# A change to a kernel

A Trainium2 kernel in Tile for eight cores. Each change is traced through the code before it is run; then its result is given, and at the end why.

## The inputs

From the reference program:

~~~python
kernel_name = 'mk_cond_resid_d4_seqx_r8_10d49c'
~~~

The reference program's inputs, by name, type and shape, before any split over the cores:

~~~text
x: bfloat16 [128, 32, 128]
cond_8: bfloat16 [128, 8]
L0_cond_skill_gate: bfloat16 [8, 128, 512]
L0_cond_skill_up: bfloat16 [8, 128, 512]
L0_cond_skill_down: bfloat16 [8, 512, 128]
L0_cond_shared_gate: bfloat16 [128, 512]
L0_cond_shared_up: bfloat16 [128, 512]
L0_cond_shared_down: bfloat16 [512, 128]
L1_cond_W_base: bfloat16 [128, 128]
L1_cond_b_base: bfloat16 [128]
L1_cond_As: bfloat16 [8, 16, 128]
L1_cond_Bs: bfloat16 [8, 128, 16]
L2_cond_weight: bfloat16 [8, 128, 128]
L2_cond_mask: bfloat16 [128, 128]
L2_cond_bias: bfloat16 [128]
L3_cond_W_up: bfloat16 [8, 256, 128]
L3_cond_b_up: bfloat16 [8, 256]
L3_cond_W_gate: bfloat16 [8, 256, 128]
L3_cond_b_gate: bfloat16 [8, 256]
L3_cond_W_down: bfloat16 [8, 128, 256]
L3_cond_b_down: bfloat16 [8, 128]
~~~

## The kernel

This version passes the check below.

~~~python
import concourse.bass as bass
from concourse.libnrt import CoreAddress, get_dma_mask_from_physical, logical_to_physical_core_id
from concourse import mybir
from concourse.dve_ops import TENSOR_MUL_SAT
BF = mybir.dt.bfloat16
F32 = mybir.dt.float32
AF = mybir.ActivationFunctionType
OP = mybir.AluOpType
AX = mybir.AxisListType
ET = mybir.EngineType
E, B = 8, 16
GROUPS = [(0, 3), (3, 4), (7, 4), (11, 3), (14, 2)]
A8 = ("core_a", "core_b", "hbm")
def input_shard_spec():
    return {"x": (A8, None, None), "cond_8": (A8, None), "L3_cond_W_up": (A8, None, None),
            "L3_cond_W_gate": (A8, None, None), "L3_cond_W_down": (A8, None, None)}
def kernel(tc, ins, outs):
    nc = tc.nc
    with tc.sbuf_pool(name="sb", bufs=1) as sb, tc.sbuf_pool(name="wk", bufs=3) as wk, \
            tc.psum_pool(name="ps", bufs=1) as ps:
        body(tc, nc, ins, outs, sb, wk, ps)
def body(tc, nc, ins, outs, sb, wk, ps):
    pe, act, dve, pool, sp = nc.tensor, nc.scalar, nc.vector, nc.gpsimd, nc.sync
    def T(name, shape, dt=BF):
        return sb.tile(shape, dt, name=name)
    def P(name, shape, tag, dt=F32):
        return ps.tile(shape, dt, name=name, tag=tag, bufs={"pg": 3, "pu": 3, "sel": 2}[tag])
    def mm(out, lhsT, rhs, start=True, stop=True, **k):
        pe.matmul(out=out, lhsT=lhsT, rhs=rhs, start=start, stop=stop, **k)
    outer = tc.manual_schedule(engines={ET.PE, ET.SP})
    outer.__enter__()
    region = tc.manual_schedule(engines={ET.DVE, ET.Activation, ET.Pool})
    region.__enter__()
    cond = T("cond", [B, E])
    sp.dma_start(out=cond[:], in_=ins["cond_8"][:, :])
    x = T("x", [128, 4, 128])
    sp.dma_start(out=x[:], in_=ins["x"][:, :, :].rearrange("b (q j) d -> (b q) j d", j=4))
    act.preload_act_table(AF.Gelu_apprx_tanh)
    wb, as_, bs = T("wb", [128, 128]), T("as", [128, 128]), T("bs", [128, E, 16])
    gw, uw, dw = [], [], []
    for n in range(E + 1):
        gw.append(T(f"gw{n}", [128, 512]))
        uw.append(T(f"uw{n}", [128, 512]))
        dw.append(T(f"dw{n}", [128, 4, 128]))
    loads = {}
    def load_expert(n):
        g, u, d = [ins[f"L0_cond_shared_{k}"][:, :] if n == 0 else ins[f"L0_cond_skill_{k}"][n - 1] for k in ("gate", "up", "down")]
        loads["g", n] = sp.dma_start(out=gw[n][:], in_=g)
        loads["u", n] = sp.dma_start(out=uw[n][:], in_=u)
        sp.dma_start(out=dw[n][:], in_=d.rearrange("(p c) d -> p c d", c=4))
    w3u, w3g, w3d = T("w3u", [128, 2, 128]), T("w3g", [128, 2, 128]), T("w3d", [128, 256])
    w2, mk = T("w2", [128, 8, 128]), T("mk", [128, 128])
    sp.dma_start(out=w3u[:], in_=ins["L3_cond_W_up"][0].rearrange("(c h) d -> h c d", c=2))
    sp.dma_start(out=w3g[:], in_=ins["L3_cond_W_gate"][0].rearrange("(c h) d -> h c d", c=2))
    sp.dma_start(out=w3d[:], in_=ins["L3_cond_W_down"][0])
    sp.dma_start(out=bs[:], in_=ins["L1_cond_Bs"][:, :, :].rearrange("e o r -> o e r"))
    sp.dma_start(out=mk[:], in_=ins["L2_cond_mask"][:, :])
    bb, b2, bia = T("bb", [128, 1]), T("b2", [128, 1]), T("bia", [128, 640])
    dve.memset(bia[:], 0.0)
    load_expert(0)
    load_expert(1)
    for e in range(2, 4):
        load_expert(e)
    sp.dma_start(out=w2[:], in_=ins["L2_cond_weight"][:, :, :].rearrange("g (l o) t -> (g l) o t", l=16))
    for e in range(4, E + 1):
        load_expert(e)
    sp.dma_start(out=bb[:], in_=ins["L1_cond_b_base"][:].unsqueeze(1))
    sp.dma_start(out=b2[:], in_=ins["L2_cond_bias"][:].unsqueeze(1))
    sp.dma_start(out=bia[0:E, 0:256], in_=ins["L3_cond_b_up"][:, :])
    sp.dma_start(out=bia[0:E, 256:512], in_=ins["L3_cond_b_gate"][:, :])
    sp.dma_start(out=bia[0:E, 512:640], in_=ins["L3_cond_b_down"][:, :])
    wall, walld = T("wall", [128, 8, 512]), T("walld", [128, 8, 256])
    every = [T(f"every{g}", [16 * n, 8, 256]) for g, (_, n) in enumerate(GROUPS)]
    cctx = tc.collective(replica_groups=[list(range(8))], shared_outs=[wall[:], walld[:]] + [t[:] for t in every], sems=len(GROUPS) + 2)
    cc = cctx.__enter__()
    warm, ones = T("warm", [128, 128]), T("ones", [128, 512])
    dve.memset(warm[:], 0.0)
    pwarm = P("pwarm", [128, 512], "sel")
    def keep_warm(n):
        for _ in range(n):
            mm(pwarm[:], warm[:], warm[:].unsqueeze(1).broadcast_to([128, 4, 128]))
    keep_warm(6)
    ident, identf = T("ident", [128, 128]), T("identf", [B, B], F32)
    pool.memset(ident[:], 0.0)
    pool.affine_select(out=ident[:], in_=ident[:], compare_op=OP.not_equal, fill=1.0, base=0, pattern=[[-1, 128]], channel_multiplier=1)
    tri = T("tri", [B, B])
    pool.memset(tri[:], 32.0)
    pool.affine_select(out=tri[:], in_=tri[:], compare_op=OP.is_ge, fill=0.0, base=0, pattern=[[1, B]], channel_multiplier=-1)
    iot = T("iot", [B, E], F32)
    pool.iota(iot[:], pattern=[[1, E]], base=0, channel_multiplier=0, allow_small_or_imprecise_dtypes=True)
    base = T("base", [1, E])
    pool.iota(base[:], pattern=[[512, E]], base=-32, channel_multiplier=0, allow_small_or_imprecise_dtypes=True)
    one, c32 = T("one", [1, B]), T("c32", [B, 1])
    pool.memset(one[:], 1.0)
    pool.memset(c32[:], 32.0)
    idw = T("idw", [B, 2, B], F32)
    for k in range(2):
        pool.tensor_scalar(out=idw[:, k], in0=ident[0:B, 0:B], scalar1=512.0 / (k + 1), scalar2=None, op0=OP.mult)
    pool.tensor_copy(out=identf[:], in_=ident[0:B, 0:B])
    xs = T("xs", [128, E, 512])
    pool.memset(xs[:, :, 0:32], 0.0)
    crep = T("crep", [B, E, 16])
    pool.tensor_copy(out=crep[:], in_=cond[:].unsqueeze(2).broadcast_to([B, E, 16]))
    pool.dma_start(out=wb[:], in_=ins["L1_cond_W_base"][:, :])
    pool.dma_start(out=as_[:], in_=ins["L1_cond_As"][:, :, :].rearrange("e r c -> (e r) c"))
    dl, ohtok = T("dl", [128, 16], F32), T("ohtok", [128, B, 32])
    dve.memset(ohtok[:], 0.0)
    dve.memset(ones[:], 1.0)
    dve.tensor_reduce(out=dl[:], in_=ident[:].rearrange("p (e l) -> p l e", e=E), axis=AX.X, op=OP.add)
    mx, mi = T("mx", [B, E]), T("mi", [B, E], mybir.dt.uint32)
    dve.max(out=mx[:], in_=cond[:])
    dve.max_index(out=mi[:], in_max=mx[:], in_values=cond[:])
    df, th, w12 = T("df", [B, 1], F32), T("th", [B, 1], F32), T("w12", [B, 2], F32)
    mif = T("mif", [B, 2], F32)
    dve.tensor_copy(out=mif[:], in_=mi[:, 0:2])
    dve.tensor_tensor(out=df[:], in0=mx[:, 0:1], in1=mx[:, 1:2], op=OP.subtract)
    oh = T("oh", [B, 2, E])
    dve.tensor_tensor(out=oh[:], in0=iot[:].unsqueeze(1).broadcast_to([B, 2, E]), in1=mif[:].unsqueeze(2).broadcast_to([B, 2, E]), op=OP.is_equal)
    act.activation(out=th[:], in_=df[:], func=AF.Tanh, scale=0.5)
    i16 = ident[0:B, 0:B]
    pcum = P("pcum", [B, E], "sel")
    mm(pcum[:], one[:], base[:], stop=False)
    mm(pcum[:], tri[:], oh[:, 0], start=False, stop=False)
    mm(pcum[:], tri[:], oh[:, 1], start=False)
    xt = T("xt", [128, 512])
    pxt = P("pxt", [128, 4, 128], "pg", BF)
    for j in range(4):
        pe.transpose(out=pxt[:, j], in_=x[:, j, :], identity=ident[:])
    pyc = P("pyc", [128, B], "pu")
    mm(pyc[:], crep[:].rearrange("b e l -> b (e l)"), i16)
    yc, yb, yc2 = T("yc", [128, B], F32), T("yb", [128, 16, B]), T("yc2", [128, B], F32)
    act.copy(out=xt[:].rearrange("p (q j) -> p j q", j=4), in_=pxt[:])
    act.copy(out=yc[:], in_=pyc[:])
    posf, junk = T("posf", [B, 2], F32), T("junk", [B, 2, E], F32)
    for k in range(2):
        dve.scalar_tensor_tensor(out=junk[:, k], in0=pcum[:], scalar=1.0, in1=oh[:, k], op0=OP.mult, op1=OP.mult, accum_out=posf[:, k:k + 1])
    prow = P("prow", [1, 72], "sel")
    mm(prow[:, 40:72], mif[:, 0:1], idw[:].rearrange("p k b -> p (k b)"))
    mm(prow[:, 32:40], c32[:], oh[:, 0], stop=False)
    mm(prow[:, 32:40], c32[:], oh[:, 1], start=False)
    for k in range(2):
        mm(prow[:, B * k:B * k + B], posf[:, k:k + 1], identf[:])
    dve.tensor_scalar(out=w12[:, 0:1], in0=th[:], scalar1=0.5, scalar2=0.5, op0=OP.mult, op1=OP.add)
    dve.tensor_scalar(out=w12[:, 1:2], in0=th[:], scalar1=-0.5, scalar2=0.5, op0=OP.mult, op1=OP.add)
    whl = T("whl", [B, 2, 2])
    dve.tensor_copy(out=whl[:, 0], in_=w12[:])
    dve.tensor_tensor(out=whl[:, 1], in0=w12[:], in1=whl[:, 0], op=OP.subtract)
    idx = T("idx", [1, 72], mybir.dt.int32)
    dve.tensor_copy(out=idx[:, 0:32], in_=prow[:, 0:32])
    dve.tensor_scalar(out=idx[:, 32:40], in0=prow[:, 32:40], scalar1=32.0, scalar2=None, op0=OP.max)
    dve.tensor_copy(out=idx[:, 40:72], in_=prow[:, 40:72])
    pw = P("pw", [128, 3, B], "sel")
    for k in range(2):
        for q in range(2):
            mm(pw[:, k], whl[:, q, k:k + 1].broadcast_to([B, 128]), i16, start=q == 0, stop=q == 1)
    mm(pw[0:E, 2], oh[:, 0], i16)
    p3 = P("p3", [128, 8, 128], "pu", BF)
    for c in range(2):
        pe.transpose(out=p3[:, c], in_=w3u[:, c], identity=ident[:])
        pe.transpose(out=p3[:, 2 + c], in_=w3g[:, c], identity=ident[:])
        pe.transpose(out=p3[:, 4 + c], in_=w3d[:, 128 * c:128 * c + 128], identity=ident[:])
    pe.transpose(out=p3[:, 6], in_=bs[:].rearrange("p e r -> p (e r)"), identity=ident[:])
    pe.transpose(out=p3[:, 7], in_=mk[:], identity=ident[:])
    mine3, mine3d, bsT, mkt = T("mine3", [128, 512]), T("mine3d", [128, 256]), T("bsT", [128, 128]), T("mkt", [128, 16, 8])
    act.copy(out=mine3[:], in_=p3[:, 0:4])
    act.copy(out=bsT[:], in_=p3[:, 6])
    def regs(engine, lo, hi, top):
        return nc.values_load_multi_w_load_instructions(idx[0:1, lo:hi], engines=[engine], min_val=0, max_val=top,
                                                        skip_runtime_bounds_check_because="slots and counts are computed above and bounded by 8 regions of 512 columns")[1]
    posv, posa, posp = regs(ET.DVE, 0, 32, 4064), regs(ET.Activation, 0, 32, 4064), regs(ET.Pool, 0, 32, 4064)
    region.__exit__(None, None, None)
    xsf = xs[:].rearrange("p e n -> p (e n)")
    moves = []
    for j in range(32):
        k, b = divmod(j, B)
        src = xt[:, 32 * b:32 * b + 32]
        n = (0, 2, 0, 1, 2, 0, 1, 2, 0, 0, 2)[j % 11]
        m = (dve.tensor_copy, act.copy, pool.tensor_copy)[n](out=xsf[:, bass.ds((posv, posa, posp)[n][j], 32)], in_=src)
        for o in moves:
            tc.declare_no_dep(m.ins, o.ins, reason="no two slots overlap")
        moves.append(m)
    region = tc.manual_schedule(engines={ET.DVE, ET.Activation, ET.Pool})
    region.__enter__()
    pool.tensor_tensor(out=wb[:], in0=wb[:], in1=ident[:], op=OP.add)
    pool.tensor_scalar(out=yc2[:], in0=yc[:], scalar1=2.0, scalar2=None, op0=OP.mult)
    pool.tensor_tensor(out=yb[:], in0=yc[:].unsqueeze(1).broadcast_to([128, 16, B]), in1=dl[:].unsqueeze(2).broadcast_to([128, 16, B]), op=OP.mult)
    bbf = T("bbf", [128, 2], F32)
    shp = {}
    def shapes(nm, et, eng):
        n = regs(et, 32, 40, 512)
        shp[nm] = [eng.shape_register(e) for e in range(E)]
        for h in range(2):
            eng.move_shape(shp[nm][4 * h:4 * h + 4], [[(1, v)] for v in n[4 * h:4 * h + 4]])
    shapes("pe", ET.PE, pe)
    dve.tensor_copy(out=mine3d[:], in_=p3[:, 4:6])
    dve.tensor_copy(out=mkt[:].rearrange("p l o -> p (l o)"), in_=p3[:, 7])
    shapes("dve", ET.DVE, dve)
    bsy = T("bsy", [128, B, 128])
    for q in range(4):
        pool.tensor_tensor(out=bsy[:, 4 * q:4 * q + 4], in0=bsT[:].unsqueeze(1).broadcast_to([128, 4, 128]),
                           in1=yc2[:, 4 * q:4 * q + 4].unsqueeze(2).broadcast_to([128, 4, 128]), op=OP.mult)
    cc.remote_dma_broadcast_einops(wall[:], mine3[:], remote_sem=cc.sems[-1], repeat="R p f -> S p R f")
    tc.add_manual_dep(cc.last_trigger.ins, loads["u", 3].ins.name, mybir.DependencyInfo(mybir.DependencyClass.Sync, mybir.DependencyReason.DATA), reason="weights that are used earlier come first")
    wk12, xb = T("wk12", [128, 2, B], F32), T("xb", [128, 512])
    m2t, lt = T("m2t", [128, B, 16, 8]), T("lt", [128, B, 128])
    pieces = {}
    def l_piece(q):
        p = pieces["l", q] = P("pl", [128, 4, 128], "sel")
        mm(p[:], wb[:], ident[:].unsqueeze(1).broadcast_to([128, 4, 128]), stop=False)
        mm(p[:], as_[:], bsy[:, 4 * q:4 * q + 4], start=False)
    def l_out(q):
        act.copy(out=lt[:, 4 * q:4 * q + 4], in_=pieces["l", q][:])
    def m2_piece(q):
        p = pieces["m", q] = P("psel", [128, 2, 16, B], "sel")
        for k in range(2):
            mm(p[:, k], w2[:, 2 * q + k, :], yb[:])
    def m2_out(q):
        dve.tensor_tensor(out=m2t[:, :, :, 2 * q:2 * q + 2].rearrange("p b l o -> p o l b"), in0=pieces["m", q][:],
                          in1=mkt[:, :, 2 * q:2 * q + 2].rearrange("p l o -> p o l").unsqueeze(3).broadcast_to([128, 2, 16, B]), op=OP.mult)
    wsu, wsd = [T(f"wsu{b}", [128, 512]) for b in range(B)], [T(f"wsd{b}", [128, 256]) for b in range(B)]
    ei = {}
    def ws_begin():
        cc.wait_inc(cc.sems[-1], 16, acquire=[wall[:]])
        ei[0], ei[1] = regs(ET.Pool, 40, 56, 3584), regs(ET.DVE, 40, 56, 3584)
    def wsd_begin():
        cc.wait_inc(cc.sems[-2], 16, acquire=[walld[:]])
        ei[2] = regs(ET.Pool, 56, 72, 1792)
    def ws(b):
        on_dve = b % 4 == 3
        (dve if on_dve else pool).tensor_copy(out=wsu[b][:], in_=wall[:].rearrange("p r f -> p (r f)")[:, bass.ds(ei[on_dve][b], 512)])
    def wsd_copy(b):
        on_dve = False
        (dve if on_dve else pool).tensor_copy(out=wsd[b][:], in_=walld[:].rearrange("p r f -> p (r f)")[:, bass.ds(ei[2 + on_dve][b], 256)])
    def send_d():
        cc.remote_dma_broadcast_einops(walld[:], mine3d[:], remote_sem=cc.sems[-2], repeat="R p f -> S p R f")
        tc.add_manual_dep(cc.last_trigger.ins, loads["g", E - 1].ins.name, mybir.DependencyInfo(mybir.DependencyClass.Sync, mybir.DependencyReason.DATA), reason="the experts' weights come first")
    ohs = T("ohs", [E, B])
    def small_out():
        act.copy(out=wk12[:], in_=pw[:, 0:2])
        act.copy(out=ohs[:], in_=pw[0:E, 2])
        pool.tensor_copy(out=ohtok[0:E], in_=ohs[:].unsqueeze(2).broadcast_to([E, B, 32]))
    def small_late():
        pool.tensor_copy(out=bbf[:, 0:1], in_=bb[:])
        pool.tensor_copy(out=bbf[:, 1:2], in_=b2[:])
    ys = T("ys", [128, E * 512])
    hx, py, pgs, pus, ges = {}, {}, {}, {}, {}
    def down(i):
        n, c = divmod(i, 4)
        if c == 0:
            py[n] = P("py", [128, 512], "sel")
            if n == 0:
                mm(py[0][:], ident[:], xt[:], stop=False)
        if n == 0:
            mm(py[0][:], dw[0][:, c, :], hx.pop(i)[:], start=False, stop=c == 3)
            return
        r = shp["pe"][n - 1]
        mm(py[n][:].shape_from_register(r), dw[n][:, c, :], hx.pop(i)[:].shape_from_register(r), start=c == 0, stop=c == 3)
    def y_out(n):
        if n == 0:
            act.copy(out=xb[:], in_=py[0][:])
            return
        d, a, y = shp["dve"][n - 1], shp["act"][n - 1], ys[:, 512 * (n - 1):512 * n]
        if n == E:
            dve.custom_op(TENSOR_MUL_SAT, out=y.shape_from_register(d), in0=ones[:].shape_from_register(d), in1=py[n][:].shape_from_register(d), s0=3.3e38, s1=-3.3e38)
        else:
            act.activation(out=y.shape_from_register(a), in_=py[n][:].shape_from_register(a), func=AF.Copy)
    def first(w, p, i):
        n, c = divmod(i, 4)
        if n == 0:
            return mm(p[:], w[0][:, c::4], xt[:])
        r = shp["pe"][n - 1]
        g = pe.matmul(out=p[:].shape_from_register(r), lhsT=w[n][:, c::4], rhs=xs[:, n - 1].shape_from_register(r), start=True, stop=True)
        if i == 4 and w is gw:
            for m in moves:
                tc.add_manual_dep(g.ins, m.ins.name, mybir.DependencyInfo(mybir.DependencyClass.Sync, mybir.DependencyReason.DATA), reason="all slots are filled")
    def gate(i):
        pgs[i] = P("pg", [128, 512], "pg")
        first(gw, pgs[i], i)
    def up(i):
        pus[i] = P("pu", [128, 512], "pu")
        first(uw, pus[i], i)
    def gelu(i):
        ges[i] = wk.tile([128, 512], BF, name="gx", bufs=8)
        if i < 4:
            act.activation(out=ges[i][:], in_=pgs.pop(i)[:], func=AF.Gelu_apprx_tanh)
        else:
            a = shp["act"][i // 4 - 1]
            act.activation(out=ges[i][:].shape_from_register(a), in_=pgs.pop(i)[:].shape_from_register(a), func=AF.Gelu_apprx_tanh)
        if i == 3:
            shapes("act", ET.Activation, act)
    def prod(i):
        hx[i] = wk.tile([128, 512], BF, name="hx", bufs=12)
        if i < 4:
            dve.tensor_tensor(out=hx[i][:], in0=ges.pop(i)[:], in1=pus.pop(i)[:], op=OP.mult)
        else:
            d = shp["dve"][i // 4 - 1]
            dve.custom_op(TENSOR_MUL_SAT, out=hx[i][:].shape_from_register(d), in0=ges.pop(i)[:].shape_from_register(d),
                          in1=pus.pop(i)[:].shape_from_register(d), s0=3.3e38, s1=-3.3e38)
    def ws_dve(q):
        if q == 0:
            ws_begin()
            for b in range(B):
                if b % 4 != 3:
                    ws(b)
            send_d()
            small_late()
        ws(4 * q + 3)
    kinds = {"g": gate, "u": up, "G": gelu, "H": prod, "d": down, "Y": y_out, "l": l_piece, "L": l_out, "m": m2_piece, "M": m2_out,
             "w": ws_dve, "s": lambda q: small_out()}
    script = ("g0 g1 g2 u0 s0 u1 G0 u2 G1 H0 g3 G2 g4 H1 G3 u3 g5 d0 H2 G4 G5 g6 g7 u4 g8 G6 H3 d1 G7 u5 G8 g9 d2 G9 H4 g10 g11 u6 H5 G10 d3 H6 G11 g12 u7 u8 Y0 l0 "
              "H7 H8 G12 g13 g14 u9 L0 u10 l1 H9 H10 G13 g15 G14 u11 d4 G15 u12 H11 u13 L1 d5 H12 d6 d7 u14 H13 Y1 u15 H14 l2 H15 m0 w0 L2 g16 g17 w1 M0 g18 G16 u16 "
              "u17 G17 u18 m1 G18 H16 g19 l3 H17 G19 M1 g20 g21 g22 L3 u19 u20 H18 m2 H19 G20 m3 G21 M2 G22 g23 u21 u22 G23 g24 g25 M3 G24 g26 G25 d8 d9 G26 g27 d10 "
              "H20 d11 G27 H21 Y2 d12 d13 u23 H22 d14 u24 H23 d15 u25 H24 Y3 d16 d17 u26 H25 g28 g29 g30 H26 u27 G28 d18 u28 G29 H27 d19 G30 u29 g31 H28 Y4 d20 d21 "
              "u30 H29 G31 d22 u31 H30 g32 g33 H31 g34 G32 d23 d24 G33 u32 u33 u34 G34 g35 H32 Y5 d25 d26 H33 G35 d27 u35 H34 Y6 d28 d29 H35 d30 d31 d32 Y7 d33 d34 "
              "d35 w2 Y8 w3")
    for w in script.split():
        kinds[w[0]](int(w[1:]))
    wsd_begin()
    act.preload_act_table(AF.Silu)
    n_g = len(GROUPS)
    pgu = [P(f"pgu{g}", [128, 4, 128], "pg") for g in range(3)]
    px2, px3, pd = (P(n, [128, B, 32], t) for n, t in (("px2", "pu"), ("px3", "pu"), ("pd", "sel")))
    pf = [P("pf0", [64, 4, 256], "sel", BF), P("pf1", [64, 4, 256], "pu", BF)]
    za, zb, x2, x3, od = (T(n, [128, B, 32]) for n in ("za", "zb", "x2", "x3", "od"))
    s3, h3 = ([T(f"{m}{g}", [128, 2, 32 * n]) for g, (_, n) in enumerate(GROUPS)] for m in ("s3_", "h3_"))
    mine = [T(f"mine{g}", [16 * n, 256]) for g, (_, n) in enumerate(GROUPS)]
    class Tail:
        def __init__(self, g):
            self.g, (self.b0, self.n) = g, GROUPS[g]
            self.bs = range(self.b0, self.b0 + self.n)
            self.s = slice(self.b0, self.b0 + self.n)
            self.pgu = pgu[g % 3][:, :, 0:32 * self.n]
            self.oh = ohtok[:, self.s].rearrange("p b n -> p (b n)")
        def zA(self):
            for b in self.bs:
                dve.scalar_tensor_tensor(out=za[:, b], in0=ys[:, bass.ds(posv[b], 32)], scalar=wk12[:, 0, b:b + 1], in1=xb[:, 32 * b:32 * b + 32], op0=OP.mult, op1=OP.add)
                pool.tensor_tensor(out=zb[:, b], in0=ys[:, bass.ds(posp[B + b], 32)], in1=wk12[:, 1, b:b + 1].broadcast_to([128, 32]), op=OP.mult)
        def bs_(self):
            for b in self.bs:
                mm(px2[:, b], lt[:, b], za[:, b], start=b == self.b0, stop=False, skip_group_check=True)
                mm(px2[:, b], lt[:, b], zb[:, b], start=False, stop=b == self.b0 + self.n - 1, skip_group_check=True)
        def x2(self):
            act.activation(out=x2[:, self.s], in_=px2[:, self.s], func=AF.Identity, bias=bbf[:, 0:1])
        def x3m(self):
            mm(px3[:, self.s], ident[:], x2[:, self.s], stop=False, skip_group_check=True)
            for b in self.bs:
                mm(px3[:, b], m2t[:, b].rearrange("p l o -> p (l o)"), x2[:, b], start=False, stop=b == self.b0 + self.n - 1, skip_group_check=True)
        def x3(self):
            act.activation(out=x3[:, self.s], in_=px3[:, self.s], func=AF.Identity, bias=bbf[:, 1:2])
        def bias(self):
            for c in range(4):
                mm(self.pgu[:, c], bia[:, 128 * c:128 * c + 128], self.oh, start=c == 0, stop=False, skip_group_check=True)
        def up(self):
            for c in range(4):
                for j, b in enumerate(self.bs):
                    mm(self.pgu[:, c, 32 * j:32 * j + 32], wsu[b][:, 128 * c:128 * c + 128], x3[:, b], start=False, stop=c == 3 and j == self.n - 1, skip_group_check=True)
        def silu(self):
            act.activation(out=s3[self.g][:], in_=self.pgu[:, 0:2], func=AF.Silu)
        def h(self):
            dve.tensor_tensor(out=h3[self.g][:], in0=s3[self.g][:], in1=self.pgu[:, 2:4], op=OP.mult)
        def down(self):
            mm(pd[:, self.s], ident[:], x3[:, self.s], start=True, stop=False, skip_group_check=True)
            mm(pd[:, self.s], bia[:, 512:640], self.oh, start=False, stop=False, skip_group_check=True)
            for j, b in enumerate(self.bs):
                for c in range(2):
                    mm(pd[:, b], wsd[b][:, 128 * c:128 * c + 128], h3[self.g][:, c, 32 * j:32 * j + 32], start=False, stop=j == self.n - 1 and c == 1, skip_group_check=True)
        def od(self):
            dve.tensor_copy(out=od[:, self.s], in_=pd[:, self.s])
        def pf(self):
            for t in range(2):
                pe.transpose(out=pf[self.g // 4][0:16 * self.n, self.g % 4, 128 * t:128 * t + 128], in_=od[:, self.s].rearrange("p b n -> p (b n)")[:, t::2], identity=ident[:])
        def mine(self):
            act.copy(out=mine[self.g][:], in_=pf[self.g // 4][0:16 * self.n, self.g % 4])
    groups = [Tail(g) for g in range(n_g)]
    order = [("zA", 0), ("bias", 0), ("bias", 1), ("zA", 1), ("bias", 2), ("bs_", 0), ("zA", 2), ("x2", 0), ("bs_", 1), ("zA", 3), ("x3m", 0),
             ("x2", 1), ("zA", 4), ("x3", 0), ("bs_", 2), ("x3m", 1), ("x2", 2), ("up", 0), ("x3", 1), ("bs_", 3), ("silu", 0), ("up", 1),
             ("x2", 3), ("h", 0), ("x3m", 2), ("bs_", 4), ("silu", 1), ("down", 0), ("x3", 2), ("bias", 3), ("h", 1), ("x2", 4), ("up", 2),
             ("od", 0), ("x3m", 3), ("down", 1), ("silu", 2), ("x3", 3), ("pf", 0), ("h", 2), ("bias", 4), ("mine", 0), ("up", 3), ("od", 1),
             ("x3m", 4), ("down", 2), ("silu", 3), ("x3", 4), ("pf", 1), ("h", 3), ("up", 4), ("od", 2), ("mine", 1), ("silu", 4),
             ("down", 3), ("pf", 2), ("h", 4), ("od", 3), ("mine", 2), ("down", 4), ("pf", 3), ("od", 4), ("mine", 3), ("pf", 4), ("mine", 4)]
    seen = 0
    for f, g in order:
        if f == "zA":
            seen += 1
        getattr(groups[g], f)()
        if f == "zA" and seen == n_g:
            for b in range(B):
                wsd_copy(b)
    region.__exit__(None, None, None)
    outer.__exit__(None, None, None)
    o = outs[0][:, :, :].rearrange("(r b) (n t) d -> b n r (t d)", r=8, t=2)
    for arm in tc.SwitchCoreId([ET.Pool, ET.SP], n=128):
        chip = arm.logical - arm.logical % 8
        phys = [logical_to_physical_core_id(chip + r, arm.node_id_4) for r in range(8)]
        me, peer = phys[arm.logical % 8], CoreAddress.from_physical(phys[0])
        mask = get_dma_mask_from_physical(me, phys[0])
        for g in range(n_g):
            cc.remote_dma(every[g][:, arm.logical % 8], mine[g][:], remote_sem=cc.sems[g], pid=peer.pnc, routing_id=peer.rid, dma_engine_mask=mask)
        if arm.logical % 8 == 0:
            total = sum(bin(get_dma_mask_from_physical(p, phys[0])).count("1") for p in phys)
            for g, (b0, n) in enumerate(GROUPS):
                cc.wait_inc(cc.sems[g], total, acquire=[every[g][:]])
                sp.dma_start(out=o[b0:b0 + n].rearrange("b n r f -> (b n) r f"), in_=every[g][:])
    cctx.__exit__(None, None, None)
~~~

## The check

Each version is built for the chip and then run in the instruction-level simulator with its race detector on. The run must end, and the outputs must be finite and agree with the reference within bounds. A version can fail by a data race, a semaphore race, a deadlock, NaN or inf, wrong values, a read of memory that it has not written, or a refusal by the build. The simulator fills memory that was never written with NaN and refuses most reads of bytes that still belong to an earlier tile. Tile gives a tile its slot at its first write; tiles of one tag take their slots in the order in which the code first writes them, while other ready work may be reordered; a deadlock over slots is found when the kernel is built. The race detector takes semaphore waits and drains, with what follows from them, as order. Queue order serves between TensorE's matmuls and transposes, except in the row-tile case below; on another engine it does not order a compute instruction's write after an earlier compute instruction's read, whatever the distance. It also counts as data races, when nothing orders them, two engines on one PSUM bank and 32-partition quadrant, reads included; two matmuls from different row tiles of one tiling mode into one bank and quadrant; and two Pool instructions in which different Q7 cores both read or both write the same 16 partitions, the cores being counted from each operand's start partition. A wait on an engine's compute instruction covers its earlier compute instructions. Most reads of SBUF or PSUM bytes last written under another tensor's name are refused, padding included.

## Change 1, to the kernel above

~~~diff
--- before.py
+++ after.py
@@ -9,7 +9,7 @@
 AX = mybir.AxisListType
 ET = mybir.EngineType
 E, B = 8, 16
-GROUPS = [(0, 3), (3, 4), (7, 4), (11, 3), (14, 2)]
+GROUPS = [(0, 4), (4, 4), (8, 4), (12, 3), (15, 1)]
 A8 = ("core_a", "core_b", "hbm")
 def input_shard_spec():
     return {"x": (A8, None, None), "cond_8": (A8, None), "L3_cond_W_up": (A8, None, None),
@@ -280,7 +280,7 @@
         pus[i] = P("pu", [128, 512], "pu")
         first(uw, pus[i], i)
     def gelu(i):
-        ges[i] = wk.tile([128, 512], BF, name="gx", bufs=8)
+        ges[i] = wk.tile([128, 512], BF, name="gx", bufs=10)
         if i < 4:
             act.activation(out=ges[i][:], in_=pgs.pop(i)[:], func=AF.Gelu_apprx_tanh)
         else:
@@ -289,7 +289,7 @@
         if i == 3:
             shapes("act", ET.Activation, act)
     def prod(i):
-        hx[i] = wk.tile([128, 512], BF, name="hx", bufs=12)
+        hx[i] = wk.tile([128, 512], BF, name="hx", bufs=16)
         if i < 4:
             dve.tensor_tensor(out=hx[i][:], in0=ges.pop(i)[:], in1=pus.pop(i)[:], op=OP.mult)
         else:
@@ -307,85 +307,98 @@
         ws(4 * q + 3)
     kinds = {"g": gate, "u": up, "G": gelu, "H": prod, "d": down, "Y": y_out, "l": l_piece, "L": l_out, "m": m2_piece, "M": m2_out,
              "w": ws_dve, "s": lambda q: small_out()}
-    script = ("g0 g1 g2 u0 s0 u1 G0 u2 G1 H0 g3 G2 g4 H1 G3 u3 g5 d0 H2 G4 G5 g6 g7 u4 g8 G6 H3 d1 G7 u5 G8 g9 d2 G9 H4 g10 g11 u6 H5 G10 d3 H6 G11 g12 u7 u8 Y0 l0 "
-              "H7 H8 G12 g13 g14 u9 L0 u10 l1 H9 H10 G13 g15 G14 u11 d4 G15 u12 H11 u13 L1 d5 H12 d6 d7 u14 H13 Y1 u15 H14 l2 H15 m0 w0 L2 g16 g17 w1 M0 g18 G16 u16 "
-              "u17 G17 u18 m1 G18 H16 g19 l3 H17 G19 M1 g20 g21 g22 L3 u19 u20 H18 m2 H19 G20 m3 G21 M2 G22 g23 u21 u22 G23 g24 g25 M3 G24 g26 G25 d8 d9 G26 g27 d10 "
-              "H20 d11 G27 H21 Y2 d12 d13 u23 H22 d14 u24 H23 d15 u25 H24 Y3 d16 d17 u26 H25 g28 g29 g30 H26 u27 G28 d18 u28 G29 H27 d19 G30 u29 g31 H28 Y4 d20 d21 "
-              "u30 H29 G31 d22 u31 H30 g32 g33 H31 g34 G32 d23 d24 G33 u32 u33 u34 G34 g35 H32 Y5 d25 d26 H33 G35 d27 u35 H34 Y6 d28 d29 H35 d30 d31 d32 Y7 d33 d34 "
-              "d35 w2 Y8 w3")
+    script = ("g0 g1 g2 u0 G0 u1 G1 u2 H0 G2 g3 H1 g4 s0 u3 G3 g5 d0 H2 G4 G5 g6 u4 g7 H3 d1 G6 G7 g8 u5 d2 G8 H4 g9 H5 u6 g10 G9 d3 H6 G10 u7 g11 u8 l0 H7 Y0 H8 G11 "
+              "g12 u9 L0 g13 u10 H9 m0 H10 g14 u11 G12 u12 M0 G13 l1 G14 H11 g15 g16 L1 H12 u13 g17 d4 H13 d5 u14 d6 u15 H14 G15 d7 u16 G16 m1 H15 G17 g18 H16 Y1 g19 "
+              "u17 G18 u18 M1 l2 G19 H17 u19 L2 H18 m2 H19 M2 m3 g20 g21 g22 M3 u20 G20 u21 u22 G21 l3 G22 H20 g23 H21 g24 L3 g25 d8 H22 u23 d9 d10 u24 w0 d11 G23 "
+              "u25 w1 G24 d12 d13 H23 G25 d14 g26 H24 d15 Y2 g27 G26 g28 H25 u26 G27 d16 u27 H26 G28 d17 g29 u28 H27 Y3 g30 d18 G29 g31 H28 u29 G30 d19 d20 H29 G31 "
+              "u30 d21 g32 H30 Y4 g33 u31 g34 G32 d22 H31 d23 G33 u32 u33 G34 d24 H32 g35 d25 Y5 u34 H33 d26 G35 d27 H34 u35 d28 Y6 d29 H35 d30 d31 d32 w2 Y7 d33 d34 "
+              "d35 w3 Y8")
     for w in script.split():
         kinds[w[0]](int(w[1:]))
     wsd_begin()
     act.preload_act_table(AF.Silu)
     n_g = len(GROUPS)
-    pgu = [P(f"pgu{g}", [128, 4, 128], "pg") for g in range(3)]
-    px2, px3, pd = (P(n, [128, B, 32], t) for n, t in (("px2", "pu"), ("px3", "pu"), ("pd", "sel")))
-    pf = [P("pf0", [64, 4, 256], "sel", BF), P("pf1", [64, 4, 256], "pu", BF)]
-    za, zb, x2, x3, od = (T(n, [128, B, 32]) for n in ("za", "zb", "x2", "x3", "od"))
+    z, x2, x3, od = T("z", [128, B, 2, 32]), T("x2", [128, B, 32]), T("x3", [128, B, 32]), T("od", [128, B, 32])
     s3, h3 = ([T(f"{m}{g}", [128, 2, 32 * n]) for g, (_, n) in enumerate(GROUPS)] for m in ("s3_", "h3_"))
     mine = [T(f"mine{g}", [16 * n, 256]) for g, (_, n) in enumerate(GROUPS)]
+    Z_ENGINE = "vvpavavpavpavapvavpavapvapvaavpp"
+    WD_ON_DVE = [0, 2, 5, 9, 13]
+    if WD_ON_DVE:
+        ei[3] = regs(ET.DVE, 56, 72, 1792)
+    def scaled(i):
+        b, k = divmod(i, 2)
+        out, w, at = z[:, b, k], wk12[:, k, b:b + 1], B * k + b
+        if Z_ENGINE[i] == "v":
+            dve.tensor_scalar(out=out, in0=ys[:, bass.ds(posv[at], 32)], scalar1=w, scalar2=None, op0=OP.mult)
+        elif Z_ENGINE[i] == "a":
+            act.activation(out=out, in_=ys[:, bass.ds(posa[at], 32)], func=AF.Copy, scale=w)
+        else:
+            pool.tensor_tensor(out=out, in0=ys[:, bass.ds(posp[at], 32)], in1=w.broadcast_to([128, 32]), op=OP.mult)
+    def wd(b):
+        v = b in WD_ON_DVE
+        (dve if v else pool).tensor_copy(out=wsd[b][:], in_=walld[:].rearrange("p r f -> p (r f)")[:, bass.ds(ei[2 + v][b], 256)])
     class Tail:
         def __init__(self, g):
             self.g, (self.b0, self.n) = g, GROUPS[g]
-            self.bs = range(self.b0, self.b0 + self.n)
+            self.bs_ = range(self.b0, self.b0 + self.n)
             self.s = slice(self.b0, self.b0 + self.n)
-            self.pgu = pgu[g % 3][:, :, 0:32 * self.n]
             self.oh = ohtok[:, self.s].rearrange("p b n -> p (b n)")
-        def zA(self):
-            for b in self.bs:
-                dve.scalar_tensor_tensor(out=za[:, b], in0=ys[:, bass.ds(posv[b], 32)], scalar=wk12[:, 0, b:b + 1], in1=xb[:, 32 * b:32 * b + 32], op0=OP.mult, op1=OP.add)
-                pool.tensor_tensor(out=zb[:, b], in0=ys[:, bass.ds(posp[B + b], 32)], in1=wk12[:, 1, b:b + 1].broadcast_to([128, 32]), op=OP.mult)
-        def bs_(self):
-            for b in self.bs:
-                mm(px2[:, b], lt[:, b], za[:, b], start=b == self.b0, stop=False, skip_group_check=True)
-                mm(px2[:, b], lt[:, b], zb[:, b], start=False, stop=b == self.b0 + self.n - 1, skip_group_check=True)
+        def bx(self):
+            self.p2 = P(f"p2_{self.g}", [128, self.n, 32], "pg")
+            for j, b in enumerate(self.bs_):
+                mm(self.p2[:, j], lt[:, b], xb[:, 32 * b:32 * b + 32], start=j == 0, stop=False, skip_group_check=True)
+        def bs(self):
+            for j, b in enumerate(self.bs_):
+                for k in range(2):
+                    mm(self.p2[:, j], lt[:, b], z[:, b, k], start=False, stop=j == self.n - 1 and k == 1, skip_group_check=True)
         def x2(self):
-            act.activation(out=x2[:, self.s], in_=px2[:, self.s], func=AF.Identity, bias=bbf[:, 0:1])
+            act.activation(out=x2[:, self.s], in_=self.p2[:], func=AF.Identity, bias=bbf[:, 0:1])
         def x3m(self):
-            mm(px3[:, self.s], ident[:], x2[:, self.s], stop=False, skip_group_check=True)
-            for b in self.bs:
-                mm(px3[:, b], m2t[:, b].rearrange("p l o -> p (l o)"), x2[:, b], start=False, stop=b == self.b0 + self.n - 1, skip_group_check=True)
+            self.p3 = P(f"p3_{self.g}", [128, self.n, 32], "sel")
+            mm(self.p3[:], ident[:], x2[:, self.s], stop=False, skip_group_check=True)
+            for j, b in enumerate(self.bs_):
+                mm(self.p3[:, j], m2t[:, b].rearrange("p l o -> p (l o)"), x2[:, b], start=False, stop=j == self.n - 1, skip_group_check=True)
         def x3(self):
-            act.activation(out=x3[:, self.s], in_=px3[:, self.s], func=AF.Identity, bias=bbf[:, 1:2])
+            dve.tensor_scalar(out=x3[:, self.s], in0=self.p3[:], scalar1=bbf[:, 1:2], scalar2=None, op0=OP.add)
         def bias(self):
+            self.pgu = P(f"pgu_{self.g}", [128, 4, 128], "pu")[:, :, 0:32 * self.n] if self.n <= 4 else None
             for c in range(4):
                 mm(self.pgu[:, c], bia[:, 128 * c:128 * c + 128], self.oh, start=c == 0, stop=False, skip_group_check=True)
         def up(self):
             for c in range(4):
-                for j, b in enumerate(self.bs):
+                for j, b in enumerate(self.bs_):
                     mm(self.pgu[:, c, 32 * j:32 * j + 32], wsu[b][:, 128 * c:128 * c + 128], x3[:, b], start=False, stop=c == 3 and j == self.n - 1, skip_group_check=True)
         def silu(self):
             act.activation(out=s3[self.g][:], in_=self.pgu[:, 0:2], func=AF.Silu)
         def h(self):
             dve.tensor_tensor(out=h3[self.g][:], in0=s3[self.g][:], in1=self.pgu[:, 2:4], op=OP.mult)
         def down(self):
-            mm(pd[:, self.s], ident[:], x3[:, self.s], start=True, stop=False, skip_group_check=True)
-            mm(pd[:, self.s], bia[:, 512:640], self.oh, start=False, stop=False, skip_group_check=True)
-            for j, b in enumerate(self.bs):
+            self.pd = P(f"pd_{self.g}", [128, self.n, 32], "sel")
+            mm(self.pd[:], ident[:], x3[:, self.s], start=True, stop=False, skip_group_check=True)
+            mm(self.pd[:], bia[:, 512:640], self.oh, start=False, stop=False, skip_group_check=True)
+            for j, b in enumerate(self.bs_):
                 for c in range(2):
-                    mm(pd[:, b], wsd[b][:, 128 * c:128 * c + 128], h3[self.g][:, c, 32 * j:32 * j + 32], start=False, stop=j == self.n - 1 and c == 1, skip_group_check=True)
+                    mm(self.pd[:, j], wsd[b][:, 128 * c:128 * c + 128], h3[self.g][:, c, 32 * j:32 * j + 32], start=False, stop=j == self.n - 1 and c == 1, skip_group_check=True)
         def od(self):
-            dve.tensor_copy(out=od[:, self.s], in_=pd[:, self.s])
+            act.copy(out=od[:, self.s], in_=self.pd[:])
         def pf(self):
+            self.pf_ = P(f"pf_{self.g}", [16 * self.n, 256], "pg", BF)
             for t in range(2):
-                pe.transpose(out=pf[self.g // 4][0:16 * self.n, self.g % 4, 128 * t:128 * t + 128], in_=od[:, self.s].rearrange("p b n -> p (b n)")[:, t::2], identity=ident[:])
+                pe.transpose(out=self.pf_[:, 128 * t:128 * t + 128], in_=od[:, self.s].rearrange("p b n -> p (b n)")[:, t::2], identity=ident[:])
         def mine(self):
-            act.copy(out=mine[self.g][:], in_=pf[self.g // 4][0:16 * self.n, self.g % 4])
-    groups = [Tail(g) for g in range(n_g)]
-    order = [("zA", 0), ("bias", 0), ("bias", 1), ("zA", 1), ("bias", 2), ("bs_", 0), ("zA", 2), ("x2", 0), ("bs_", 1), ("zA", 3), ("x3m", 0),
-             ("x2", 1), ("zA", 4), ("x3", 0), ("bs_", 2), ("x3m", 1), ("x2", 2), ("up", 0), ("x3", 1), ("bs_", 3), ("silu", 0), ("up", 1),
-             ("x2", 3), ("h", 0), ("x3m", 2), ("bs_", 4), ("silu", 1), ("down", 0), ("x3", 2), ("bias", 3), ("h", 1), ("x2", 4), ("up", 2),
-             ("od", 0), ("x3m", 3), ("down", 1), ("silu", 2), ("x3", 3), ("pf", 0), ("h", 2), ("bias", 4), ("mine", 0), ("up", 3), ("od", 1),
-             ("x3m", 4), ("down", 2), ("silu", 3), ("x3", 4), ("pf", 1), ("h", 3), ("up", 4), ("od", 2), ("mine", 1), ("silu", 4),
-             ("down", 3), ("pf", 2), ("h", 4), ("od", 3), ("mine", 2), ("down", 4), ("pf", 3), ("od", 4), ("mine", 3), ("pf", 4), ("mine", 4)]
-    seen = 0
-    for f, g in order:
-        if f == "zA":
-            seen += 1
-        getattr(groups[g], f)()
-        if f == "zA" and seen == n_g:
-            for b in range(B):
-                wsd_copy(b)
+            act.copy(out=mine[self.g][:], in_=self.pf_[:])
+    tails = [Tail(g) for g in range(n_g)]
+    script = ("wd:15 wd:4 bx:1 bx:0 wd:6 wd:0 bx:2 bias:0 z:4 z:16 z:14 z:6 z:13 z:15 z:21 bias:2 z:7 z:8 z:12 z:2 z:3 z:1 bias:1 z:5 z:0 z:10 z:11 z:9 z:22 z:19 "
+              "z:20 bs:0 z:24 z:25 z:26 z:27 bs:1 z:23 z:18 z:28 z:17 x2:0 z:30 z:29 wd:9 bs:2 z:31 x2:1 wd:5 wd:8 x3m:0 wd:2 wd:13 x2:2 bx:3 wd:1 bs:3 x3:0 x3m:1 "
+              "wd:10 bx:4 x2:3 bs:4 up:0 x3:1 x2:4 wd:7 x3m:2 wd:3 x3m:3 silu:0 up:1 x3:2 wd:14 x3:3 h:0 x3m:4 wd:12 up:2 silu:1 x3:4 wd:11 bias:3 h:1 silu:2 down:0 "
+              "up:3 h:2 od:0 down:1 silu:3 pf:0 h:3 od:1 down:2 mine:0 pf:1 od:2 down:3 mine:1 bias:4 up:4 pf:2 od:3 silu:4 pf:3 mine:2 h:4 mine:3 down:4 od:4 pf:4 "
+              "mine:4")
+    for w in script.split():
+        f, g = w.split(":")
+        if f in ("z", "wd"):
+            (scaled if f == "z" else wd)(int(g))
+        else:
+            getattr(tails[int(g)], f)()
     region.__exit__(None, None, None)
     outer.__exit__(None, None, None)
     o = outs[0][:, :, :].rearrange("(r b) (n t) d -> b n r (t d)", r=8, t=2)
~~~

### Trace

1. The diff in order.
 - GROUPS becomes 4, 4, 4, 3, 1 tokens; this resizes `every`, `mine`, `s3`, `h3`, the slices of `o` and the final remote DMAs.
 - `gx` goes from 8 to 10 slots, `hx` from 12 to 16.
 - The main script is reordered (tags pg, pu, sel).
 - `za`/`zb` become `z` [128,16,2,32], written by DVE, ACT or Pool through posv, posa and posp.
 - `wd` copies five of the `wsd` tiles on DVE through the new `ei[3]`.
 - Tail PSUM tiles become one per group: p2 and pf on pg, pgu on pu, p3 and pd on sel.
 - `bx` adds `lt`·`xb`; `x3` moves from ACT to DVE, `od` from DVE to ACT.
 - The tail order becomes a string script.

2. Groups. They start at 0, 4, 8, 12, 15 and end at 16, with no gap. The last group has a 16-partition `mine4` [16,256] and `every4` [16,8,256]; `o[15:16]` gives 16 rows. Does the smaller DMA still meet its count? `total` sums mask bits over the eight senders and does not use n. The code keeps one semaphore per group and `len(GROUPS)` is still 5, so `cc.sems[-1]` and `[-2]` stay distinct. Closed.

3. Main script, tag pg (3 slots). Tile g_i needs G_(i-3) to be reachable without g_i. First: `g2` needs pxt, read by `act.copy` to `xt` earlier. `G0` precedes `g3`, `G1` precedes `g4`, `G2` precedes `g5`. Middle: G15, G16 precede g18, g19; G17, G18, G19 precede g20, g21, g22; G23 precedes g26. Last: G30, G31 precede g33, g34, and G32 precedes g35. No cycle.

4. Tag pu (3 slots). u_i needs H_(i-3). `u2` needs p3, whose readers (mine3, bsT, mine3d, mkt) are all coded before the script. H0 precedes u3, H2 u5, H5 u8, H13 u16, H17 u20, H22 u25, H28 u31, H31 u34, H32 u35. Each producer is also in place: G_i and u_i stand before H_i throughout, for instance u30 before H30 and u35 before H35.

5. Tag sel (2 slots). First-write order: pwarm, pcum, prow, pw, py0, l0, m0, l1, py1, m1, l2, m2, m3, l3, py2 to py8.
 - py0 takes prow's slot after the idx copies.
 - l0 takes pw's: does the later `s0` leave pw unread? `s0` is before `u3`, well ahead of l0.
 - m0 needs Y0; l1 needs L0; py1 (d4) needs M0; m1 needs L1; l2 needs Y1; m2 needs M1; m3 needs L2; l3 needs M2; d8 needs M3; d12 needs L3. All are earlier.
 - d16 follows Y2, d20 Y3, d24 Y4, d28 Y5, d32 Y6.
Every wait points backwards.

6. `hx` and `gx`. H_i needs d_(i-16): H16 needs d0, H20 d4, H23 d7, H24 d8, H35 d19; each precedes. G_i needs H_(i-10), with large slack. Each d_i has H_i before it: d30 and d31 at the end use H30 and H31, and d35 follows H35. `shapes("act")` still occurs in G3, before G4 and Y1.

7. Space. gx adds 2 × 1 KiB and hx 4 × 1 KiB; z is 2 KiB, equal to za plus zb. The large tiles (27 KiB of expert weights, 24 KiB wsu/wsd, 20 KiB every, 12 KiB wall/walld, 8 KiB each xs and ys) leave the total far below 208 KiB.

8. `Z_ENGINE` has 32 letters (four runs of eight). The tail script names each z index once. Before `bs:0`: 4, 6, 7, 2, 3, 1, 5, 0. Before `bs:1`: 14, 13, 15, 8, 12, 10, 11, 9. Before `bs:2`: 16, 21, 22, 19, 20, 23, 18, 17. Before `bs:3`: 24 to 29. Before `bs:4`: 30, 31. So no unwritten z reaches PE. The index `at = B * k + b` matches slot j of the moves, `k, b = divmod(j, B)`.

9. Are the scale operands legal? `wk12` is float32, [128,1] per slice. DVE takes it as a pointer scalar. On ACT, `func=AF.Copy, scale=w`: the Trainium skill on ScalarE lets scale be a [128,1] pointer. Silu is preloaded, but the page says that copy and other cheap functions sit in every set, and Identity was used there already. Pool multiplies SBUF operands only.

10. Ordering of `ys`: Y1 to Y7 on ACT and Y8 on DVE write it; the dynamic reads by all three engines are accesses of the tile `ys`, so Tile adds the waits. posa was loaded on Activation for all 32 slots, so the registers belong to that engine. Live registers: DVE loads `ei[3]` after w3, when `ei[1]` has had its last use, so the sets do not pile up.

11. `wd`. Does DVE read `walld` unguarded? `cc.wait_inc(cc.sems[-2], 16, acquire=[walld[:]])` runs in `wsd_begin()` before either register load, and wall is already shared by Pool and DVE after one such acquire. `ei[2 + v]` picks 2 for Pool and 3 for DVE; top 1792 = 7 × 256 and 1792 + 256 = 2048 columns, inside. All sixteen wd indices appear; 0 to 3 precede `down:0`, and 11, the last, precedes `down:2`.

12. Tail pg: p2_1, p2_0, p2_2, p2_3, p2_4, pf0 to pf4. `bx:3` needs x2:0, `bx:4` x2:1, `pf:0` x2:2, `pf:1` x2:3, `pf:2` x2:4, `pf:3` mine:0, `pf:4` mine:1: all earlier. Tail pu: pgu_0, pgu_2, pgu_1; `bias:3` follows h:0 and `bias:4` follows h:2.

13. Tail sel: x3m 0 to 4, then down 0 to 4. x3m:2 follows x3:0, x3m:3 x3:1, x3m:4 x3:2, down:0 x3:3, down:1 x3:4, down:2 od:0, down:3 od:1, down:4 od:2. None waits on a later line.

14. Accumulation. In `bx`, `start=j == 0` clears the bank's bits; later columns find clear bits and overwrite, then `bs` adds, as the Trainium skill on PSUM describes. Each p2 has its own bank, so the interleaved groups cannot clear each other. `p3` and `pd` start over their full width; `bias` starts at c 0 and overwrites at c 1 to 3. Values: lt·(xb + z0 + z1) equals the former lt·(za + zb), with differences only in bf16 rounding.

15. Transposes: `pf_` [16n,256] in bf16 takes 128 contiguous columns per t, even and aligned, read by one ACT copy. The method `bs` and attribute `bs_` do not clash; nor do `pf` and `pf_`.

16. Nothing found fails. The riskiest new access is the DVE read of `walld` together with ACT's dynamic reads of `ys`; `acquire=[walld[:]]` and Tile's tracking of `ys` close them. The forecast is a pass, with residual doubt over unseen register allocation and the 16-partition remote DMA.

Verdict before the run: it passes the check (chance of passing: 85 in 100).

### Result

The version passed the check.

## Why change 1 passed

A near version deadlocked:

~~~text
concourse.bass_interp.DeadlockException: Deadlock detected!
Tile hx_837 (needed by I-838, InstCustomDveAnt from kernel.py::297) is waiting for a slot of tag 'hx' (without tag= or offset=, a tile's tag is its name) of pool 'wk' (bufs=12); all of that tag's slots are held by hx_728, hx_734, hx_739, hx_751, hx_753, hx_771, hx_775, hx_781, hx_800, hx_807, hx_813, hx_829.
Tile pu_845 (needed by I-846, InstMatmult from kernel.py::272) is waiting for a slot of tag 'pu' (without tag= or offset=, a tile's tag is its name) of pool 'ps' (bufs=3); all of that tag's slots are held by pu_815, pu_831, pu_839.
[cut]
~~~

From that version to this one (the hunks that bear on the fault; 4 others are left out):

~~~diff
--- before.py
+++ after.py
@@ -290,5 +290,5 @@
             shapes("act", ET.Activation, act)
     def prod(i):
-        hx[i] = wk.tile([128, 512], BF, name="hx", bufs=12)
+        hx[i] = wk.tile([128, 512], BF, name="hx", bufs=16)
         if i < 4:
             dve.tensor_tensor(out=hx[i][:], in0=ges.pop(i)[:], in1=pus.pop(i)[:], op=OP.mult)
@@ -308,10 +308,10 @@
     kinds = {"g": gate, "u": up, "G": gelu, "H": prod, "d": down, "Y": y_out, "l": l_piece, "L": l_out, "m": m2_piece, "M": m2_out,
              "w": ws_dve, "s": lambda q: small_out()}
-    script = ("g0 g1 g2 u0 G0 u1 G1 u2 H0 G2 g3 H1 g4 s0 u3 G3 g5 d0 H2 G4 G5 g6 u4 g7 G6 d1 H3 G7 g8 u5 g9 G8 d2 G9 H4 u6 g10 H5 d3 G10 H6 u7 g11 u8 l0 Y0 H7 H8 G11 "
-              "g12 u9 g13 L0 u10 u11 m0 H9 g14 H10 G12 u12 H11 G13 l1 G14 M0 g15 g16 u13 g17 L1 H12 u14 m1 H13 u15 G15 H14 u16 G16 l2 M1 G17 g18 g19 H15 u17 L2 m2 "
-              "H16 u18 H17 G18 u19 M2 G19 l3 w0 d4 g20 w1 L3 g21 g22 w2 d5 d6 d7 w3 u20 G20 G21 m3 H18 G22 H19 g23 u21 H20 Y1 g24 G23 M3 g25 u22 u23 G24 d8 g26 G25 "
-              "d9 d10 g27 G26 H21 d11 d12 G27 d13 H22 d14 u24 d15 H23 Y2 g28 H24 u25 g29 Y3 u26 G28 g30 d16 G29 H25 u27 d17 G30 d18 g31 H26 u28 d19 H27 G31 d20 u29 "
-              "d21 H28 d22 u30 Y4 g32 g33 H29 g34 u31 G32 H30 d23 d24 G33 u32 d25 H31 G34 u33 g35 d26 H32 d27 Y5 u34 G35 H33 u35 d28 H34 Y6 d29 d30 d31 H35 d32 d33 "
-              "d34 Y7 d35 Y8")
+    script = ("g0 g1 g2 u0 G0 u1 G1 u2 H0 G2 g3 H1 g4 s0 u3 G3 g5 d0 H2 G4 G5 g6 u4 g7 H3 d1 G6 G7 g8 u5 d2 G8 H4 g9 H5 u6 g10 G9 d3 H6 G10 u7 g11 u8 l0 H7 Y0 H8 G11 "
+              "g12 u9 L0 g13 u10 H9 m0 H10 g14 u11 G12 u12 M0 G13 l1 G14 H11 g15 g16 L1 H12 u13 g17 d4 H13 d5 u14 d6 u15 H14 G15 d7 u16 G16 m1 H15 G17 g18 H16 Y1 g19 "
+              "u17 G18 u18 M1 l2 G19 H17 u19 L2 H18 m2 H19 M2 m3 g20 g21 g22 M3 u20 G20 u21 u22 G21 l3 G22 H20 g23 H21 g24 L3 g25 d8 H22 u23 d9 d10 u24 w0 d11 G23 "
+              "u25 w1 G24 d12 d13 H23 G25 d14 g26 H24 d15 Y2 g27 G26 g28 H25 u26 G27 d16 u27 H26 G28 d17 g29 u28 H27 Y3 g30 d18 G29 g31 H28 u29 G30 d19 d20 H29 G31 "
+              "u30 d21 g32 H30 Y4 g33 u31 g34 G32 d22 H31 d23 G33 u32 u33 G34 d24 H32 g35 d25 Y5 u34 H33 d26 G35 d27 H34 u35 d28 Y6 d29 H35 d30 d31 d32 w2 Y7 d33 d34 "
+              "d35 w3 Y8")
     for w in script.split():
         kinds[w[0]](int(w[1:]))
~~~

The place that could break most easily is the order of `hx` products against down projections, since a wait on a later line of the script has no way out if that line stands, on its engine, behind work that needs the waiting instruction.

In the near version the script puts `H16` before `d4`, and only `d0` to `d3` stand before it. H4 to H15 are then the twelve live `hx` tiles of `bufs=12`. The message fits: `hx_837` waits while twelve tiles hold every slot. These are H16 and H4 to H15, since H12 to H15 find `d0` to `d3` done and H16 is the first that finds no slot. DVE stops there. On PE `u18` still finds a slot; `u19` follows it and needs the `pu` slot that H16 would free. The three tiles that keep `pu_845` waiting are u16 to u18. `d4`, which would free H4's slot, is behind `u19` on PE. So H16 waits for d4, d4 for u19 and u19 for H16. Tile finds this while building, so no program existed.

This version removes it twice. `bufs=16` covers the greatest live count, 14 (H8 to H21, before `d8`). The new script also puts `d4` after `H12`, `d5` after `H13` and `d7` after `H14`, so `H16` finds `d4` done. Either edit alone was not run.

That slots follow the code's write order is Tile's rule. The message shows the two slot waits of the cycle; that `d4` stands behind `u19` is read from the script. The tail's per-group tiles likewise reuse slots only after earlier readers.

The trace in hindsight. The forecast was right. Steps 3 to 6 decided it: H16 needs d0, H20 d4, H24 d8 and H35 d19, each earlier, and u_i after H_(i-3). Step 6 gave the rule for `hx` and tested five of its twenty reuses (the other fifteen hold too), but gave no peak; it is 14 of 16. Steps 12 and 13 close the tail the same way.

Step 10's remark on live registers and step 2's on the 16-partition remote DMA rested on unseen allocation and routing code. The pass settles both for this build and simulator run. It says nothing about the chip.

To carry over. When a hand-ordered script or a `bufs` count changes, list each tile's producer and last reader in script order, and check that the reader freeing a slot is never behind an instruction that itself waits for the stalled write; here `H16` against `u19` and `d4`.
